# Edge convolution: gather indices copied on the Pool engine between its indirect DMAs, in place of the Vector copies and the filler iota

A Trainium2 kernel in raw Bass, reviewed for correctness before it was run.

## The reference

~~~python
import numpy as np
import jax
import jax.numpy as jnp
def _softmax(x, axis=-1):
    return jax.nn.softmax(x, axis=axis)
def _gelu(x):
    return jax.nn.gelu(x, approximate=True)
def _silu(x):
    return jax.nn.silu(x)
def _sigmoid(x):
    return jax.nn.sigmoid(x)
def _layernorm(x, axis=-1, eps=1e-05):
    m = jnp.mean(x, axis=axis, keepdims=True)
    v = jnp.var(x, axis=axis, keepdims=True)
    return (x - m) / jnp.sqrt(v + eps)
def _scatter_add(tgt, idx, src, axis=0):
    return tgt.at[idx].add(src)
def _segment_sum(src, seg, n):
    return jax.ops.segment_sum(src, seg, n)
kernel_name = 'mk_gnn_resnorm_d4_gnn_r16_1fafc5'
def setup_inputs(seed: int=0):
    np.random.seed(seed)
    _w = jnp.asarray
    def _rec_inputs():
        import jax
        import jax.numpy as jnp
        _gk = jax.random.key(seed)
        x = -0.0001006 + 1 * jax.random.normal(jax.random.fold_in(_gk, 1), (3125, 96), jnp.float32)
        _s = jax.random.randint(jax.random.fold_in(_gk, 2), (25000,), 0, 3125, jnp.int32)
        _d = jax.random.randint(jax.random.fold_in(_gk, 3), (25000,), 0, 3125, jnp.int32)
        _loop = jnp.arange(3125, dtype=jnp.int32)
        src = jnp.concatenate([_s, _d, _loop])
        dst = jnp.concatenate([_d, _s, _loop])
        _o = jnp.argsort(dst, stable=True)
        src = src[_o]
        dst = dst[_o]
        edge_attr_32 = 0.000196303 + 1.00016 * jax.random.normal(jax.random.fold_in(_gk, 11), (53125, 32), jnp.float32)
        return (x, src, dst, edge_attr_32)
    x, src, dst, edge_attr_32 = _rec_inputs()
    def _L0_gnn_setup():
        import jax, jax.numpy as jnp
        import numpy as np
        N_NODES = 3125
        N_FEAT = 96
        N_EDGES = 50000
        K_HOPS = 2
        key = jax.random.key(seed)
        k1, k2 = jax.random.split(key)
        x = jax.random.normal(k1, (N_NODES, N_FEAT), dtype=jnp.float32)
        edge_index = jax.random.randint(k2, (2, N_EDGES), 0, N_NODES, dtype=jnp.int64)
        return {'x': x, 'edge_index': edge_index}
    _L0_gnn_all = _L0_gnn_setup()
    _L0_gnn_in = {k: v for k, v in _L0_gnn_all.items() if k in ()}
    del _L0_gnn_all
    def _L1_gnn_setup():
        import jax, jax.numpy as jnp
        import numpy as np
        N, E = (3125, 50000)
        DIN = DOUT = 96
        DE = 32
        def _egnn_conv(x, src, dst, edge_attr, W_msg, W_edge, W_root, b):
            msg = x[src] @ W_msg + edge_attr @ W_edge
            agg = jax.ops.segment_max(msg, dst, num_segments=x.shape[0])
            agg = jnp.where(jnp.isneginf(agg), 0.0, agg)
            return agg + x @ W_root + b
        key = jax.random.key(seed)
        ks = jax.random.split(key, 10)
        rn = lambda k, sh, sc: jax.random.normal(k, sh, jnp.float32) * sc
        return {'X': rn(ks[0], (N, DIN), 1.0), 'edge_index': jax.random.randint(ks[1], (2, E), 0, N, jnp.int32), 'edge_attr': rn(ks[2], (E, DE), 1.0), 'W1_msg': rn(ks[3], (DIN, DOUT), DIN ** (-0.5)), 'W1_edge': rn(ks[4], (DE, DOUT), DE ** (-0.5)), 'W1_root': rn(ks[5], (DIN, DOUT), DIN ** (-0.5)), 'b1': jnp.zeros((DOUT,), jnp.float32), 'W2_msg': rn(ks[6], (DOUT, DOUT), DOUT ** (-0.5)), 'W2_edge': rn(ks[7], (DE, DOUT), DE ** (-0.5)), 'W2_root': rn(ks[8], (DOUT, DOUT), DOUT ** (-0.5)), 'b2': jnp.zeros((DOUT,), jnp.float32)}
    _L1_gnn_all = _L1_gnn_setup()
    _L1_gnn_in = {k: v for k, v in _L1_gnn_all.items() if k in ('W1_msg', 'W1_edge', 'W1_root', 'b1', 'W2_msg', 'W2_edge', 'W2_root', 'b2')}
    del _L1_gnn_all
    def _L2_gnn_setup():
        import jax, jax.numpy as jnp
        import numpy as np
        K = 16
        ALPHA = 0.1
        key = jax.random.key(seed)
        k1, k2 = jax.random.split(key)
        N, E, D = (3125, 50000, 96)
        x = jax.random.normal(k1, (N, D), dtype=jnp.float32)
        edge_index = jax.random.randint(k2, (2, E), 0, N, dtype=jnp.int64)
        return {'x': x, 'edge_index': edge_index}
    _L2_gnn_all = _L2_gnn_setup()
    _L2_gnn_in = {k: v for k, v in _L2_gnn_all.items() if k in ()}
    del _L2_gnn_all
    def _L3_gnn_setup():
        import jax, jax.numpy as jnp
        import numpy as np
        from jax.ops import segment_sum
        N_NODES = 3125
        N_EDGES = 50000
        D_IN = 96
        D_OUT = 96
        EPS = 1e-05
        def _gcn_conv(x, row, col, n, W, b):
            ones = jnp.ones(row.shape[0], dtype=x.dtype)
            deg = segment_sum(ones, col, num_segments=n)
            dinv = jnp.where(deg > 0, jax.lax.rsqrt(deg), 0.0)
            norm = dinv[row] * dinv[col]
            xw = x @ W
            msg = xw[row] * norm[:, None]
            return segment_sum(msg, col, num_segments=n) + b
        key = jax.random.key(seed)
        ks = jax.random.split(key, 9)
        return {'x': jax.random.normal(ks[0], (N_NODES, D_IN), dtype=jnp.float32), 'edge_index': jax.random.randint(ks[1], (2, N_EDGES), 0, N_NODES, dtype=jnp.int64), 'W1': jax.random.normal(ks[2], (D_IN, D_IN), dtype=jnp.float32) / np.sqrt(D_IN), 'b1': jax.random.normal(ks[3], (D_IN,), dtype=jnp.float32) * 0.1, 'gn_weight': 1.0 + 0.1 * jax.random.normal(ks[4], (D_IN,), dtype=jnp.float32), 'gn_bias': 0.1 * jax.random.normal(ks[5], (D_IN,), dtype=jnp.float32), 'gn_mean_scale': 1.0 + 0.1 * jax.random.normal(ks[6], (D_IN,), dtype=jnp.float32), 'W2': jax.random.normal(ks[7], (D_IN, D_OUT), dtype=jnp.float32) / np.sqrt(D_IN), 'b2': jax.random.normal(ks[8], (D_OUT,), dtype=jnp.float32) * 0.1}
    _L3_gnn_all = _L3_gnn_setup()
    _L3_gnn_in = {k: v for k, v in _L3_gnn_all.items() if k in ('W1', 'b1', 'gn_weight', 'gn_bias', 'gn_mean_scale', 'W2', 'b2')}
    del _L3_gnn_all
    return {'x': x, 'src': src, 'dst': dst, 'edge_attr_32': edge_attr_32, 'L1_gnn_W1_msg': _L1_gnn_in['W1_msg'], 'L1_gnn_W1_edge': _L1_gnn_in['W1_edge'], 'L1_gnn_W1_root': _L1_gnn_in['W1_root'], 'L1_gnn_b1': _L1_gnn_in['b1'], 'L1_gnn_W2_msg': _L1_gnn_in['W2_msg'], 'L1_gnn_W2_edge': _L1_gnn_in['W2_edge'], 'L1_gnn_W2_root': _L1_gnn_in['W2_root'], 'L1_gnn_b2': _L1_gnn_in['b2'], 'L3_gnn_W1': _L3_gnn_in['W1'], 'L3_gnn_b1': _L3_gnn_in['b1'], 'L3_gnn_gn_weight': _L3_gnn_in['gn_weight'], 'L3_gnn_gn_bias': _L3_gnn_in['gn_bias'], 'L3_gnn_gn_mean_scale': _L3_gnn_in['gn_mean_scale'], 'L3_gnn_W2': _L3_gnn_in['W2'], 'L3_gnn_b2': _L3_gnn_in['b2']}
def reference(x, src, dst, edge_attr_32, L1_gnn_W1_msg, L1_gnn_W1_edge, L1_gnn_W1_root, L1_gnn_b1, L1_gnn_W2_msg, L1_gnn_W2_edge, L1_gnn_W2_root, L1_gnn_b2, L3_gnn_W1, L3_gnn_b1, L3_gnn_gn_weight, L3_gnn_gn_bias, L3_gnn_gn_mean_scale, L3_gnn_W2, L3_gnn_b2):
    import jax
    import jax.numpy as jnp
    def _L0_gnn_ref(x, edge_index):
        import jax, jax.numpy as jnp
        import numpy as np
        N_NODES = 3125
        N_FEAT = 96
        N_EDGES = 50000
        K_HOPS = 2
        N = x.shape[0]
        loops = jnp.arange(N, dtype=edge_index.dtype)
        src = jnp.concatenate([edge_index[0], loops])
        dst = jnp.concatenate([edge_index[1], loops])
        ew = jnp.ones(src.shape[0], dtype=x.dtype)
        deg = jax.ops.segment_sum(ew, dst, num_segments=N)
        deg_inv_sqrt = jnp.where(deg > 0, jax.lax.rsqrt(deg), jnp.zeros_like(deg))
        norm = deg_inv_sqrt[src] * ew * deg_inv_sqrt[dst]
        def hop(h):
            return jax.ops.segment_sum(norm[:, None] * h[src], dst, num_segments=N)
        h = x
        for _ in range(K_HOPS):
            h = hop(h)
        return h
    def _L1_gnn_ref(X, edge_index, edge_attr, W1_msg, W1_edge, W1_root, b1, W2_msg, W2_edge, W2_root, b2):
        import jax, jax.numpy as jnp
        import numpy as np
        N, E = (3125, 50000)
        DIN = DOUT = 96
        DE = 32
        def _egnn_conv(x, src, dst, edge_attr, W_msg, W_edge, W_root, b):
            msg = x[src] @ W_msg + edge_attr @ W_edge
            agg = jax.ops.segment_max(msg, dst, num_segments=x.shape[0])
            agg = jnp.where(jnp.isneginf(agg), 0.0, agg)
            return agg + x @ W_root + b
        src, dst = (edge_index[0], edge_index[1])
        c1 = jax.nn.leaky_relu(_egnn_conv(X, src, dst, edge_attr, W1_msg, W1_edge, W1_root, b1))
        c2 = jax.nn.leaky_relu(_egnn_conv(c1, src, dst, edge_attr, W2_msg, W2_edge, W2_root, b2))
        return c2
    def _L2_gnn_ref(x, edge_index):
        import jax, jax.numpy as jnp
        import numpy as np
        K = 16
        ALPHA = 0.1
        N = x.shape[0]
        loop = jnp.arange(N, dtype=edge_index.dtype)
        row = jnp.concatenate([edge_index[0], loop])
        col = jnp.concatenate([edge_index[1], loop])
        deg = jax.ops.segment_sum(jnp.ones_like(col, dtype=x.dtype), col, num_segments=N)
        deg_inv_sqrt = jnp.where(deg > 0, jax.lax.rsqrt(jnp.maximum(deg, 1e-30)), 0.0)
        norm = (deg_inv_sqrt[row] * deg_inv_sqrt[col])[:, None]
        h = x
        for _ in range(K):
            h_neighbors = jax.ops.segment_sum(norm * h[row], col, num_segments=N)
            h = (1.0 - ALPHA) * h_neighbors + ALPHA * x
        return h
    def _L3_gnn_ref(x, edge_index, W1, b1, gn_weight, gn_bias, gn_mean_scale, W2, b2):
        import jax, jax.numpy as jnp
        import numpy as np
        from jax.ops import segment_sum
        N_NODES = 3125
        N_EDGES = 50000
        D_IN = 96
        D_OUT = 96
        EPS = 1e-05
        def _gcn_conv(x, row, col, n, W, b):
            ones = jnp.ones(row.shape[0], dtype=x.dtype)
            deg = segment_sum(ones, col, num_segments=n)
            dinv = jnp.where(deg > 0, jax.lax.rsqrt(deg), 0.0)
            norm = dinv[row] * dinv[col]
            xw = x @ W
            msg = xw[row] * norm[:, None]
            return segment_sum(msg, col, num_segments=n) + b
        n = x.shape[0]
        loops = jnp.arange(n, dtype=edge_index.dtype)
        row = jnp.concatenate([edge_index[0], loops])
        col = jnp.concatenate([edge_index[1], loops])
        h = _gcn_conv(x, row, col, n, W1, b1)
        mean = jnp.mean(h, axis=0)
        hc = h - gn_mean_scale * mean
        var = jnp.mean(hc * hc, axis=0)
        h = gn_weight * hc * jax.lax.rsqrt(var + EPS) + gn_bias
        h = jax.nn.relu(h)
        return _gcn_conv(h, row, col, n, W2, b2)
    edge_index = jnp.stack([src, dst])
    x = _layernorm(x + _L0_gnn_ref(x, edge_index), axis=-1)
    x = _layernorm(x + _L1_gnn_ref(x, edge_index, edge_attr_32, L1_gnn_W1_msg, L1_gnn_W1_edge, L1_gnn_W1_root, L1_gnn_b1, L1_gnn_W2_msg, L1_gnn_W2_edge, L1_gnn_W2_root, L1_gnn_b2), axis=-1)
    x = _layernorm(x + _L2_gnn_ref(x, edge_index), axis=-1)
    x = _layernorm(x + _L3_gnn_ref(x, edge_index, L3_gnn_W1, L3_gnn_b1, L3_gnn_gn_weight, L3_gnn_gn_bias, L3_gnn_gn_mean_scale, L3_gnn_W2, L3_gnn_b2), axis=-1)
    return x
_drawn_inputs = setup_inputs
def setup_inputs(seed=0):
    import zlib
    import numpy as np
    out = dict(_drawn_inputs(seed))
    spreads = {'L1_gnn_b1': (0.0, 0.1), 'L1_gnn_b2': (0.0, 0.267)}
    factors = {}
    for name, (base, spread) in spreads.items():
        noise = np.random.default_rng([zlib.crc32(name.encode()), seed]).standard_normal(out[name].shape)
        drawn = base * np.exp(spread * noise) if base else spread * noise
        out[name] = jnp.asarray(drawn.astype(out[name].dtype))
    for name, factor in factors.items():
        out[name] = (out[name] * factor).astype(out[name].dtype)
    return out
~~~

## The kernel before

This version failed with a data race:

~~~text
RaceCondition: Single-core race (core 0)
WRITE(c1_pause) without proper synchronization with prior op WRITE(c1_pause) which is Pool instruction #203, but this WRITE is only synchronized with Pool instructions through #200.
Prior Instruction I-4693 :  PL Iota out=[dt.float16@c1_pause_set:[[128, 128], [1, 128]]] pattern=[[1, 128]] base=0 channel_multiplier=0 
Current Instruction I-4697 :  PL Iota out=[dt.float16@c1_pause_set:[[128, 128], [1, 128]]] pattern=[[1, 128]] base=0 channel_multiplier=0 
~~~

Parts that the change does not touch are left out, as marked.

~~~python
import concourse.bass as bass
from concourse import mybir
from contextlib import ExitStack, contextmanager
F32 = mybir.dt.float32
F16 = mybir.dt.float16
BF16 = mybir.dt.bfloat16
I32 = mybir.dt.int32
ALU = mybir.AluOpType
ACT = mybir.ActivationFunctionType
X_AXIS = mybir.AxisListType.X
N, F, E = 3125, 96, 53125
P = 125
T = N // P
C = E // P
SRC_MID = N // 2
YS = 16.0
LO = 2048.0
NEG = -3.0e38
MAGIC = 1.5 * 2.0 ** 23
K = 128
W = 25
S = P // W
NW = N // W
WK = -(-E // (NW * K))
WIN = WK * K
HOTW = T * W + 1
ATW = N + 3
BLK = 4
BANK = 512
G = 5
GE = G * P
HB = 5
EPS = 1e-5
ET = 128
NE_T = 416
EP = NE_T * ET
CH = 104
GT = 4
GW = GT * ET
IT = 16
N_IT = NE_T // IT
FROM_POOL = 11
CHUNKS = (range(0, 5), range(5, 9), range(9, 13), range(13, 17), range(17, 21), range(21, 25))
NC = len(CHUNKS)
RING = 2 * max(len(r) for r in CHUNKS)
AE = 4 * 32
NPREP = 25
PREP = 32 * E // (P * NPREP)
# ... lines 49 to 56 left out
def phase_semaphores(nc):
    made = []
    def sem(name):
        made.append(nc.alloc_semaphore(name=name))
# ... lines 61 to 64 left out
def build(nc, x, src, dst, src_cols, ea_t, w, out):
    top = ExitStack()
    with top:
        def keep(name, shape, dt):
            return top.enter_context(nc.sbuf_tensor(name, shape, dt))
        def sem(name):
            return top.enter_context(nc.semaphore(name))
# ... lines 72 to 80 left out
        ev_d = nc.dram_tensor("edge_values", (E + WIN, 3), F32).ap()
        mask_d = nc.dram_tensor("segment_mask", (1, EP), BF16).ap()
        src_d = nc.dram_tensor("sources", (1, EP), F16).ap()
        y_d = nc.dram_tensor("messages", (N, 2 * F), F16).ap()
        root_d = nc.dram_tensor("root_parked", (P, T, F), F32).ap()
        scan_d = nc.dram_tensor("running_max", (EP, F), F32).ap()
# ... lines 87 to 92 left out
        ctx["ea_d"] = nc.dram_tensor("attr_halves", (2, 32, E), F16).ap()
# ... lines 94 to 99 left out
        with ExitStack() as st:
            y1 = st.enter_context(nc.sbuf_tensor("y1", [P, T, 2 * F], F16))
            node_product(ctx, "c1w", xs, "W1_msg", "W1_root", "b1", y16=y1)
            edge_conv(ctx, "c1", "W1_edge", y1)
        with ExitStack() as st:
            y2 = st.enter_context(nc.sbuf_tensor("y2", [P, T, 2 * F], F16))
            with ExitStack() as s2:
                c1 = s2.enter_context(nc.sbuf_tensor("c1", [P, T, F], F32))
# ... lines 108 to 110 left out
        with ExitStack() as st:
            c2 = st.enter_context(nc.sbuf_tensor("c2", [P, T, F], F32))
            conv_result(ctx, "c2r", c2, xs)
        with ExitStack() as st:
# ... lines 115 to 120 left out
            hops(ctx, "g2", hs, h, 1.0, 0.0, 0, 1, bias="g_b2", norm=xs, out=out)
def bc(ap, n):
    return ap.unsqueeze(2).to_broadcast([ap.shape[0], ap.shape[1], n])
def node_view(dram):
    return dram.rearrange("(t p) f -> p t f", p=P)
def build_counts(c, src, dst, xs, x):
    nc = c["nc"]
    with ExitStack() as st:
        def sb(name, shape, dt):
            return st.enter_context(nc.sbuf_tensor(name, shape, dt))
# ... lines 131 to 136 left out
def edge_values(c, st, src, dst, tab, xs, x):
    nc, sem, ident = c["nc"], c["sem"], c["ident"]
    def sb(name, shape, dt):
        return st.enter_context(nc.sbuf_tensor(name, shape, dt))
# ... lines 141 to 160 left out
    ps = st.enter_context(nc.psum_tensor("hist_ps", [128, BANK], F32))
    ps2 = st.enter_context(nc.psum_tensor("start_ps", [128, BANK], F32))
    ps3 = st.enter_context(nc.psum_tensor("index_ps", [128, BANK], F32))
# ... lines 164 to 169 left out
    with nc.Block() as block:
        @block.sync
        def _(sp):
# ... lines 173 to 176 left out
            for i in range(GT):
                rows = min(CH, E // ET - i * CH)
                sp.dma_start(by_tile[0:rows, i, :], src[i * CH * ET:(i * CH + rows) * ET].rearrange("(t p) -> t p", p=ET)).then_inc(s_cols, 16)
            sp.dma_start(by_tile[E // ET % CH:E // ET % CH + 1, GT - 1, 0:E % ET],
                         src[E // ET * ET:E].rearrange("(o p) -> o p", o=1)).then_inc(s_cols, 16)
            sp.wait_ge(s_ev, 1)
            sp.dma_start(ev_flat[0:3 * E].rearrange("(p c) -> p c", p=P), ev[:, :, :].rearrange("p c a -> p (c a)")).then_inc(s_store, 16)
# ... lines 184 to 196 left out
        def _(pool):
            pool.memset(pv[:, :], -1).then_inc(s_iota, 1)
            pool.memset(by_tile, 0).then_inc(s_zero, 1)
            pool.iota(i25[:, :], pattern=[[1, T]], base=0, channel_multiplier=0,
                      allow_small_or_imprecise_dtypes=True).then_inc(s_iota, 1)
            pool.iota(pidx[:, :], pattern=[[0, 1]], base=0, channel_multiplier=1,
                      allow_small_or_imprecise_dtypes=True).then_inc(s_iota, 1)
            pool.iota(fidx[:, :], pattern=[[1, K]], base=0, channel_multiplier=0,
                      allow_small_or_imprecise_dtypes=True).then_inc(s_iota, 1)
            pool.iota(tab["iota"][:, :], pattern=[[1, HOTW]], base=0, channel_multiplier=0,
                      allow_small_or_imprecise_dtypes=True).then_inc(s_iota, 1)
            pool.iota(tab["wbase"][:, :], pattern=[[W, NW]], base=0, channel_multiplier=0,
                      allow_small_or_imprecise_dtypes=True).then_inc(s_iota, 1)
        @block.vector
        def _(v):
# ... lines 212 to 285 left out
def table_rounds(c, st, sem, tab):
    nc, at, iota, wbase, start_i = c["nc"], c["at"], tab["iota"], tab["wbase"], tab["start_i"]
    def sb(name, shape, dt):
        return st.enter_context(nc.sbuf_tensor(name, shape, dt))
# ... lines 290 to 295 left out
    ps = st.enter_context(nc.psum_tensor("count_ps", [128, 3, 2, BANK], F32))
    ps_deg = st.enter_context(nc.psum_tensor("deg_ps", [128, BANK], F32))
# ... lines 298 to 302 left out
    FIRST = BLK * P
    POOL_WINDOW = 2
    STEPS = 5
# ... lines 306 to 314 left out
    def edges_from(first):
        return c["ev_d"][bass.ds(first, WIN), :].rearrange("(p k) a -> p (k a)", p=K)
    def key_steps(v, edges, base, k_out, l_out, tmp):
        yield (lambda: v.tensor_tensor(k_out, edges[0], base, ALU.subtract),
               lambda: v.tensor_tensor(tmp, edges[2], base, ALU.subtract))
# ... lines 320 to 323 left out
    with nc.Block() as block:
# ... lines 325 to 341 left out
        def _(pool):
            pool.sem_inc(s_bank, S)
            pool.sem_inc(s_flush, S)
            load(pool, POOL_WINDOW, POOL_WINDOW)
            def tile(t, more):
                if more:
                    load_next(pool, POOL_WINDOW, t + 1)
# ... lines 349 to 357 left out
        def _(v):
# ... lines 359 to 362 left out
            def step(now):
                for make in now:
                    last = make()
                last.then_inc(s_step, 1)
            def tile(t, more):
                v.wait_ge(s_step, STEPS * t + STEPS)
                v.wait_ge(s_low, S * t + 1)
# ... lines 370 to 424 left out
    with nc.Block() as block:
# ... lines 426 to 441 left out
        def _(v):
            def on_round(r):
                v.tensor_scalar(start[:, 0:NW], start[:, 0:NW], float(WIN), float(E), ALU.add, ALU.min).then_inc(s_round, 1)
                v.wait_ge(s_round, 2 * r + 1)
                v.tensor_copy(start_i[:, :], start[:, 0:NW]).then_inc(s_round, 1)
# ... lines 447 to 488 left out
def degrees(c):
    nc, sem, at, ident = c["nc"], c["sem"], c["at"], c["ident"]
    with ExitStack() as st:
        def sb(name, shape, dt):
            return st.enter_context(nc.sbuf_tensor(name, shape, dt))
# ... lines 494 to 497 left out
        ps2 = st.enter_context(nc.psum_tensor("end_ps", [128, BANK], F32))
        flat = at[:, :, :].rearrange("p t d -> p (t d)")
        def diagonals(eng, tiles):
            for k in tiles:
                a = flat[:, k * (ATW + P):k * (ATW + P) + P]
                eng.tensor_tensor(a, a, ident[0:P, 0:P], ALU.add)
        s_tri, s_sq, s_ch, s_end, s_iota, s_root = (sem(f"d_{n}") for n in ("tri", "sq", "chain", "end", "iota", "root"))
        with nc.Block() as block:
            @block.gpsimd
            def _(pool):
                pool.iota(pidx[:, :], pattern=[[0, 1]], base=0, channel_multiplier=1,
                          allow_small_or_imprecise_dtypes=True).then_inc(s_iota, 1)
                pool.iota(fidx[:, :], pattern=[[1, P]], base=0, channel_multiplier=0,
                          allow_small_or_imprecise_dtypes=True).then_inc(s_iota, 1)
                diagonals(pool, range(T // 2 + 3, T))
            @block.tensor
            def _(pe):
                pe.wait_ge(s_tri, 1)
                pe.matmul(ps2[0:P, 0:T], tri[:, :], deg[:, :], start=True, stop=False)
                pe.matmul(ps2[0:P, 0:T], one_row[:, :], c["start_f"][:, :], start=False, stop=True).then_inc(s_end, 1)
            @block.scalar
            def _(act):
# ... lines 520 to 545 left out
def hop_state(c, st, tag, teleports=True):
    nc = c["nc"]
    def sb(name, shape, dt):
        return st.enter_context(nc.sbuf_tensor(f"{tag}_{name}", shape, dt))
# ... lines 550 to 558 left out
class AttrHalves:
    def __init__(self, c, st, tag):
        def sb(name, dt):
            return st.enter_context(c["nc"].sbuf_tensor(f"{tag}_{name}", [P, 2, PREP], dt))
# ... lines 563 to 567 left out
    def sync(self, sp):
# ... lines 569 to 578 left out
        for k in range(2):
            sp.wait_ge(self.s_stored[k], 32 * len(range(k, NPREP, 2)))
    def scalar(self, act, n):
        act.wait_ge(self.s_raw[n % 2], 16 * (n // 2) + 16)
# ... lines 583 to 591 left out
class RowNorm:
    def __init__(self, c, st, tag, xs, sq, n=G):
# ... lines 594 to 596 left out
        self.mean, self.var, self.y, self.e = (
            st.enter_context(nc.sbuf_tensor(f"{tag}_{k}", [P, n], F32)) for k in ("mean", "var", "y", "e"))
# ... lines 599 to 625 left out
def hops(c, tag, h, x0, keep, teleport, pairs, tail, norm=None, bias=None, out=None, halves=None):
# ... lines 627 to 629 left out
    NG = T // G
    with ExitStack() as st:
        ps = st.enter_context(nc.psum_tensor(f"{tag}_ps", [128, HB, BANK], F32))
# ... lines 633 to 636 left out
        b_sb = st.enter_context(nc.sbuf_tensor(f"{tag}_bias", [P, F], F32)) if bias else None
# ... lines 638 to 646 left out
        with nc.Block() as block:
# ... lines 648 to 675 left out
            def _(act):
                for g in range(NG):
                    gs = slice(g * G, (g + 1) * G)
                    act.wait_ge(s_pre, g + 1)
                    act.activation(u[0][:, gs, 0:F], uf[:, gs, :], ACT.Copy, scale=1.0 / LO).then_inc(s_prehi, 1)
                if xa is not None:
                    act.activation(xa, uf[:, :, :], ACT.Copy, scale=teleport).then_inc(s_prehi, 1)
                act.wait_ge(s_cl, 1)
                def one(hop, t, n, last_hop):
# ... lines 685 to 687 left out
                    act.activation(clo[:, b, :], ps[0:P, b, F:2 * F], ACT.Copy, scale=cl[:, t:t + 1]).then_inc(s_clo, 1)
                    if not last_hop:
                        if xa is not None:
                            act.wait_ge(s_uf, n)
                        else:
                            act.wait_ge(s_w, n + HB)
                        act.activation(u[(hop + 1) % 2][:, t, 0:F], uf[:, t, :], ACT.Copy, scale=1.0 / LO).then_inc(s_hi, 1)
# ... lines 695 to 700 left out
            def _(v):
# ... lines 702 to 714 left out
                v.wait_ge(s_cl, 1)
                v.wait_ge(s_prehi, NG + 1 if xa is not None else NG)
                if bias:
                    v.wait_ge(s_b, 16)
# ... lines 719 to 725 left out
                def one(hop, t, n, last_hop):
# ... lines 727 to 730 left out
                    v.wait_ge(s_w, n + HB)
                    if xa is not None:
                        v.tensor_tensor(uf[:, t, :], uf[:, t, :], xa[:, t, :], ALU.add).then_inc(s_uf, 1)
                    if not last_hop:
                        v.wait_ge(s_hi, n)
                        v.scalar_tensor_tensor(u[(hop + 1) % 2][:, t, F:2 * F], u[(hop + 1) % 2][:, t, 0:F], -LO,
                                               uf[:, t, :], ALU.mult, ALU.add).then_inc(s_u, 1)
                    elif t % G == G - 1:
                        if xa is not None:
                            v.wait_ge(s_uf, n)
                        finish(t // G)
                program(v, one)
def node_product(c, tag, xs, w1, w2=None, bias=None, hs=None, graph_norm=False, y16=None, conv=None):
    nc, sem, ident = c["nc"], c["sem"], c["ident"]
    m = 2 * F if w2 else F
    per = 2 if w2 else G
    turns = [range(i, min(i + BLK, T)) for i in range(0, T, BLK)]
    batches = [range(i, min(i + per, T)) for i in range(0, T, per)]
    kk = F + 1 if w2 else F
    with ExitStack() as st:
        def sb(name, shape, dt=F32):
            return st.enter_context(nc.sbuf_tensor(f"{tag}_{name}", shape, dt))
        wc = sb("w", [kk, m])
        xt = sb("xt", [kk, N]) if w2 else hs["wide"][0:F, :]
        y = y16 if w2 else hs["uf"]
        root = conv.root if conv else sb("root", [P, T, F]) if w2 else None
        par = sb("par", [F, 3]) if graph_norm else None
        part = sb("part", [F, 2 * len(turns)]) if graph_norm else None
        col = sb("col", [F, 8]) if graph_norm else None
        junk = hs["u"][0] if graph_norm else None
        pt = st.enter_context(nc.psum_tensor(f"{tag}_pt", [128, 3, BANK], F32))
        py = st.enter_context(nc.psum_tensor(f"{tag}_py", [128, 4, BANK], F32))
# ... lines 763 to 765 left out
        NT = len(turns)
        def of(r, width):
            b = r.start // per
            return py[0:P, b % 4, 0:len(r) * m].rearrange("p (t f) -> p t f", f=m)[:, :, width]
        def groups_before(b):
            return -(-min(T, (-(-batches[b].stop // BLK) + 1) * BLK) // G)
        with nc.Block() as block:
            @block.sync
            def _(sp):
# ... lines 775 to 777 left out
                if graph_norm:
                    with nc.allow_non_contiguous_dma(reason="vectors of F values, one to a partition"):
                        for i, name in enumerate(("gn_weight", "gn_bias", "gn_scale")):
                            sp.dma_start(par[:, i:i + 1], c["w"][name].rearrange("(f o) -> f o", o=1)).then_inc(s_w, 16)
                if w2:
                    sp.dma_start(wc[0:F, F:m], c["w"][w2]).then_inc(s_w, 16)
                    sp.dma_start(wc[F:kk, F:m], c["w"][bias].rearrange("(o f) -> o f", o=1)).then_inc(s_w, 16)
                    yv, rv = node_view(c["y_d"]), c["root_d"]
                    cuts = [0, 6, 12, 18, 22, T]
                    for a, b in zip(cuts, cuts[1:]):
                        sp.wait_ge(s_o, -(-b // per))
                        sp.dma_start(yv[:, a:b, :], y[:, a:b, :]).then_inc(s_st, 16)
                        sp.dma_start(rv[:, a:b, :], root[:, a:b, :]).then_inc(s_st, 16)
                    sp.wait_ge(s_st, 32 * (len(cuts) - 1))
            @block.tensor
            def _(pe):
                def turn(i):
# ... lines 795 to 800 left out
                    last.then_inc(s_t, 1)
                for i in range(NT if graph_norm else 2):
                    turn(i)
                pe.wait_ge(s_w, n_w)
                if w2:
                    pe.wait_ge(s_scaled, 3)
                if graph_norm:
                    pe.wait_ge(s_n, NT + 1)
                done = NT if graph_norm else 2
                for b, r in enumerate(batches):
                    while done < NT and r.stop > (done - 1) * BLK:
                        turn(done)
                        done += 1
                    if not graph_norm:
                        pe.wait_ge(s_c, (r.stop - 1) // BLK + 1)
                    if b >= 4:
                        pe.wait_ge(s_o, b - 3)
                    for j, t in enumerate(r):
                        last = pe.matmul(py[0:P, b % 4, j * m:(j + 1) * m], xt[:, t * P:(t + 1) * P], wc[:, :],
                                         start=True, stop=True)
                    last.then_inc(s_y, 1)
            @block.scalar
            def _(act):
                def copy(i):
                    r = turns[i]
                    act.wait_ge(s_t, i + 1)
                    a = dict(accum_out=part[:, i:i + 1]) if graph_norm else {}
                    act.activation(xt[0:F, r.start * P:r.stop * P], pt[0:F, i % 3, 0:len(r) * P], ACT.Copy, **a).then_inc(s_c, 1)
                if graph_norm:
                    for i in range(NT):
                        copy(i)
                    act.wait_ge(s_m, 1)
                    for i, r in enumerate(turns):
                        act.activation(junk[0:F, :, :].rearrange("p t f -> p (t f)")[:, r.start * P:r.stop * P],
                                       xt[0:F, r.start * P:r.stop * P], ACT.Square, bias=col[:, 0:1],
# ... lines 836 to 839 left out
                    act.activation(xt[0:F, :], xt[0:F, :], ACT.Relu, bias=col[:, 5:6], scale=col[:, 4:5]).then_inc(s_n, 1)
                elif not w2:
                    for i in range(NT):
                        copy(i)
                if w2:
                    done = 0
                    for b, r in enumerate(batches):
                        while done < NT and r.stop + 2 * per > done * BLK:
                            copy(done)
# ... lines 849 to 856 left out
            def _(v):
# ... lines 858 to 873 left out
                    v.wait_ge(s_m, 3)
                    ch(v.reciprocal(col[:, 3:4], col[:, 2:3]))
                    newton(v, ch, col[:, 3:4], col[:, 6:7], col[:, 1:2])
                    ch(v.tensor_tensor(col[:, 4:5], col[:, 3:4], par[:, 0:1], ALU.mult))
                    v.scalar_tensor_tensor(col[:, 5:6], col[:, 0:1], col[:, 4:5], par[:, 1:2], ALU.mult, ALU.add).then_inc(s_m, 1)
                group = 0
                for b, r in enumerate(batches):
                    while conv and group < groups_before(b):
                        conv.vector(v, ch, group)
                        group += 1
                    if w2:
                        v.wait_ge(s_hi, b + 1)
                        v.tensor_tensor(y[:, r.start:r.stop, F:m], of(r, slice(0, F)), y[:, r.start:r.stop, 0:F], ALU.subtract)
                        v.tensor_copy(root[:, r.start:r.stop, :], of(r, slice(F, m))).then_inc(s_o, 1)
                    else:
                        v.wait_ge(s_y, b + 1)
                        v.tensor_copy(y[:, r.start:r.stop, :], of(r, slice(0, F))).then_inc(s_o, 1)
def edge_conv(c, tag, w_edge, y):
    nc, ident, ident16, ea_d = c["nc"], c["ident"], c["ident16"], c["ea_d"]
    idx_all = c["idx_all"]
    TAKEN = IT - FROM_POOL
    TE = TAKEN * ET
    NB = -(-TAKEN // 2)
    HALF = RING // 2
    last_it = N_IT - 1
    LEFT = E - (EP - GW)
    LEFT_TAKEN = E - (EP - TE)
    by_dma = [[j for j in range(GT) if g * GT + j < FROM_POOL] for g in range(GT)]
    with ExitStack() as st:
        sem = st.enter_context(phase_semaphores(nc))
        def sb(name, shape, dt):
            return st.enter_context(nc.sbuf_tensor(f"{tag}_{name}", shape, dt))
        gat = sb("gathered", [ET, IT, 2 * F], F16)
        idx = sb("idx", [ET, GT, GT], I32)
        pause = sb("pause", [128, 128], F16)
        scanned = sb("scanned", [F, 2, GW], F32)
        attr = sb("attr", [AE, 2, GW], F16)
        mk = sb("mask", [F, 2, GW], BF16)
        back = sb("back", [ET, 2, GT * F], F32)
        wf = back[:, 0, 0:F]
        we = sb("we", [AE, F], F16)
        srcs = sb("srcs", [P, TE], F16)
        off = sb("offset_srcs", [P, TE], F16)
        hot = sb("hot", [P, RING, TE], F16)
        lane = sb("lane", [P, 1], F32)
        msg = st.enter_context(nc.psum_tensor(f"{tag}_msg", [128, 2, BANK], F32))
        acc = st.enter_context(nc.psum_tensor(f"{tag}_taken", [128, NB, BANK], F32))
        tr = st.enter_context(nc.psum_tensor(f"{tag}_tr", [128, 2, BANK], F32))
        s_w, s_wf, s_we, s_init, s_zero, s_idx, s_msg, s_scan, s_tr, s_back, s_gate, s_srcs, s_off, s_hot, s_took, s_evac = (
            sem(f"{tag}_{n}") for n in ("w", "wf", "we", "init", "zero", "idx", "msg", "scan", "tr", "back", "gate", "srcs",
                                        "off", "hot", "took", "evac"))
        s_gat = [sem(f"{tag}_gat{g}") for g in range(GT)]
        s_ea, s_mk, s_st = ([sem(f"{tag}_{n}{k}") for k in range(2)] for n in ("ea", "mk", "st"))
        scan_v = c["scan_d"].rearrange("(g j p) f -> g p j f", j=GT, p=ET)
        halves_v = ea_d.rearrange("h r e -> (h r) e")
        with nc.Block() as block:
            @block.sync
            def _(sp):
                def load_srcs(i, width):
                    sp.wait_ge(s_off, i + 1)
                    sp.sem_inc(s_gate, 1)
                    sp.dma_start(srcs[:, 0:width], c["src_d"][:, bass.ds(i * (IT * ET) + FROM_POOL * ET, width)]
                                 .to_broadcast([P, width])).then_inc(s_srcs, 16)
                def load_group(i, g, width):
                    n = i * GT + g
                    k = g % 2
                    sp.wait_ge(s_msg, n + (GT - 1))
                    sp.sem_inc(s_gate, 1)
                    for q in (0, AE // 2):
                        sp.dma_start(attr[q:q + AE // 2, k, 0:width], halves_v[:, bass.ds(n * GW, width)]).then_inc(s_ea[k], 16)
                    sp.wait_ge(s_scan, n + (GT - 1))
                    sp.sem_inc(s_gate, 1)
                    sp.dma_start(mk[:, k, 0:width], c["mask_d"][:, bass.ds(n * GW, width)].to_broadcast([F, width])).then_inc(s_mk[k], 16)
                for k in range(4):
                    sp.dma_start(wf[32 * k:32 * k + 32, :], c["w"][w_edge]).then_inc(s_w, 16)
                load_srcs(0, TE)
                with sp.Fori(0, last_it - 1) as i:
                    load_srcs(i + 1, TE)
                    for g in range(GT):
                        load_group(i, g, GW)
                load_srcs(last_it, LEFT_TAKEN)
                with sp.Fori(last_it - 1, last_it) as i:
                    for g in range(GT):
                        load_group(i, g, GW)
                for g in range(GT):
                    load_group(last_it, g, LEFT if g == GT - 1 else GW)
            @block.gpsimd
            def _(pool):
                for s in (s_msg, s_scan, s_tr, s_back):
                    pool.sem_inc(s, GT)
                pool.sem_inc(s_off, 1)
                for s in s_st:
                    pool.sem_inc(s, 16)
                pool.iota(lane[:, :], pattern=[[0, 1]], base=0, channel_multiplier=-1,
                          allow_small_or_imprecise_dtypes=True).then_inc(s_init, 1)
                with pool.Fori(0, N_IT) as i:
                    for g in range(GT):
                        if not by_dma[g]:
                            continue
                        n = i * GT + g
                        pool.wait_ge(s_msg, n + 1)
                        pool.wait_ge(s_idx, i * len([b for b in by_dma if b]) + (g + 1))
                        pool.sem_inc(s_gate, 1)
                        for j in by_dma[g]:
                            pool.indirect_dma_start(
                                out=gat[:, g * GT + j, :], out_offset=None, in_=c["y_d"],
                                in_offset=bass.IndirectOffsetOnAxis(ap=idx[:, g, j:j + 1], axis=0),
                            ).then_inc(s_gat[g], 16)
                            pool.iota(pause[:, :], pattern=[[1, 128]], base=0, channel_multiplier=0,
                                      allow_small_or_imprecise_dtypes=True)
            @block.tensor
            def _(pe):
                def messages(i, g):
                    n = i * GT + g
                    k = g % 2
                    pe.wait_ge(s_scan, n + (GT - 1))
                    pe.wait_ge(s_ea[k], 64 * i + 32 * (g // 2) + 32)
                    pe.matmul(msg[0:F, k, :], we[:, :], attr[:, k, :], start=True, stop=False)
                    if by_dma[g]:
                        pe.wait_ge(s_gat[g], 16 * len(by_dma[g]) * i + 16 * len(by_dma[g]))
                    if len(by_dma[g]) < GT:
                        pe.wait_ge(s_evac, i + 1)
                    for j in range(GT):
                        to, row = msg[0:F, k, j * ET:(j + 1) * ET], gat[:, g * GT + j, :]
                        pe.matmul(to, row[:, 0:F], ident16[:, :], start=False, stop=False)
                        last = pe.matmul(to, row[:, F:2 * F], ident16[:, :], start=False, stop=(j == GT - 1))
                    last.then_inc(s_msg, 1)
                def take(i, h):
                    if h == 0:
                        pe.wait_ge(s_evac, i)
                    pe.wait_ge(s_hot, i * NC + h + 1)
                    for k, t in enumerate(CHUNKS[h]):
                        for j in range(TAKEN):
                            last = pe.matmul(acc[:, j // 2, j % 2 * (2 * F):(j % 2 + 1) * (2 * F)],
                                             hot[:, h % 2 * HALF + k, j * ET:(j + 1) * ET], y[:, t, :],
                                             start=(t == 0 and j % 2 == 0), stop=(t == T - 1), skip_group_check=True)
                    last.then_inc(s_took, 1)
                def turn_back(i, g):
                    n = i * GT + g
                    pe.wait_ge(s_back, n + (GT - 1))
                    pe.wait_ge(s_scan, n + (GT + 1))
                    for j in range(GT):
                        last = pe.transpose(tr[0:ET, g % 2, j * F:(j + 1) * F], scanned[0:F, g % 2, j * ET:(j + 1) * ET], ident[0:F, 0:F])
                    last.then_inc(s_tr, 1)
                def body(i, more):
                    messages(i, 0)
                    if more:
                        take(i + 1, 0)
                        take(i + 1, 1)
                    messages(i, 1)
                    turn_back(i, 0)
                    if more:
                        take(i + 1, 2)
                        take(i + 1, 3)
                    messages(i, 2)
                    turn_back(i, 1)
                    messages(i, 3)
                    if more:
                        take(i + 1, 4)
                    turn_back(i, 2)
                    if more:
                        take(i + 1, 5)
                    turn_back(i, 3)
                pe.wait_ge(s_we, 2)
                pe.sem_inc(s_evac, 1)
                for h in range(NC):
                    take(0, h)
                with pe.Fori(0, last_it) as i:
                    body(i, True)
                body(last_it, False)
            @block.vector
            def _(v):
                def one_hots(i, h, took=None):
                    v.wait_ge(s_off, i + 2)
                    if took is not None:
                        v.wait_ge(s_took, took)
                    for k, t in enumerate(CHUNKS[h]):
                        last = v.tensor_scalar(hot[:, h % 2 * HALF + k, :], off[:, :], float(t * P - SRC_MID), None, ALU.is_equal)
                    last.then_inc(s_hot, 1)
                def scan(i, g):
                    n = i * GT + g
                    k = g % 2
                    v.wait_ge(s_mk[k], 32 * i + 16 * (g // 2) + 16)
                    v.wait_ge(s_tr, n + (GT - 1))
                    v.wait_ge(s_scan, n + GT)
                    v.wait_ge(s_msg, n + (GT + 1))
                    v.tensor_tensor_scan(scanned[0:F, k, :], mk[:, k, :], msg[0:F, k, :],
                                         scanned[0:F, 1 - k, GW - 1:GW], ALU.add, ALU.max).then_inc(s_scan, 1)
                def next_indices(i, g):
                    v.tensor_copy(idx[:, g, :], idx_all[:, bass.ds((i + 1) * IT + g * GT, GT)]).then_inc(s_idx, 1)
                def body(i, more, further):
                    scan(i, 0)
                    if more:
                        next_indices(i, 0)
                        one_hots(i + 1, 2, (i + 1) * NC + 1)
                        one_hots(i + 1, 3, (i + 1) * NC + 2)
                    scan(i, 1)
                    if more:
                        next_indices(i, 1)
                        one_hots(i + 1, 4, (i + 1) * NC + 3)
                    scan(i, 2)
                    if more:
                        next_indices(i, 2)
                        one_hots(i + 1, 5, (i + 1) * NC + 4)
                    scan(i, 3)
                    if further:
                        one_hots(i + 2, 0, (i + 1) * NC + 5)
                        one_hots(i + 2, 1, (i + 1) * NC + 6)
                v.memset(scanned[0:F, 1, GW - 1:GW], 0.0).then_inc(s_zero, 1)
                v.wait_ge(s_zero, 1)
                for g in range(GT):
                    if by_dma[g]:
                        v.tensor_copy(idx[:, g, :], idx_all[:, g * GT:(g + 1) * GT]).then_inc(s_idx, 1)
                v.wait_ge(s_w, 64)
                v.tensor_scalar(wf[:, :], wf[:, :], YS, None, ALU.mult).then_inc(s_wf, 1)
                v.wait_ge(s_wf, 1)
                v.tensor_copy(we[:, :], wf[:, :]).then_inc(s_we, 1)
                v.wait_ge(s_we, 1)
                v.tensor_tensor(we[64:AE, :], wf[64:AE, :], we[64:AE, :], ALU.subtract).then_inc(s_we, 1)
                for h in range(NC):
                    one_hots(0, h, h - 1 if h >= 2 else None)
                one_hots(1, 0, NC - 1)
                one_hots(1, 1, NC)
                with v.Fori(0, last_it - 1) as i:
                    body(i, True, True)
                with v.Fori(last_it - 1, last_it) as i:
                    body(i, True, False)
                body(last_it, False, False)
            @block.scalar
            def _(act):
                def offset_srcs(i):
                    act.wait_ge(s_srcs, 16 * i + 16)
                    act.activation(off[:, :], srcs[:, :], ACT.Identity, bias=lane[:, 0:1]).then_inc(s_off, 1)
                def evacuate(i):
                    act.wait_ge(s_took, i * NC + NC)
                    act.wait_ge(s_msg, i * GT + GT)
                    for b in range(NB):
                        n = min(2, TAKEN - 2 * b)
                        last = act.activation(gat[:, FROM_POOL + 2 * b:FROM_POOL + 2 * b + n, :],
                                              acc[:, b, 0:n * 2 * F].rearrange("p (j f) -> p j f", f=2 * F), ACT.Copy)
                    last.then_inc(s_evac, 1)
                def send_back(i, g):
                    n = i * GT + g
                    act.wait_ge(s_st[g % 2], 32 * i + 16 * (g // 2) + 16)
                    act.wait_ge(s_tr, n + (GT + 1))
                    act.activation(back[:, g % 2, :], tr[0:ET, g % 2, 0:GT * F], ACT.Copy, scale=1.0 / YS).then_inc(s_back, 1)
                    act.wait_ge(s_back, n + (GT + 1))
                    act.dma_start(scan_v[bass.ds(n, 1), :, :, :].rearrange("o p j f -> (o p) j f"),
                                  back[:, g % 2, :].rearrange("p (j f) -> p j f", f=F)).then_inc(s_st[g % 2], 16)
                def body(i, more, further):
                    send_back(i, 0)
                    send_back(i, 1)
# ... lines 1126 to 1128 left out
                    send_back(i, 2)
                    if more:
                        evacuate(i + 1)
                    send_back(i, 3)
# ... lines 1133 to 1137 left out
                evacuate(0)
                with act.Fori(0, last_it - 1) as i:
                    body(i, True, True)
                with act.Fori(last_it - 1, last_it) as i:
                    body(i, True, False)
                body(last_it, False, False)
                for k in range(2):
                    act.wait_ge(s_st[k], 16 * 2 * N_IT + 16)
class ConvResult:
    def __init__(self, c, st, tag, res):
        self.c, self.res = c, res
        self.root = st.enter_context(c["nc"].sbuf_tensor(f"{tag}_root", [P, T, F], F32))
        self.s_maxima = [c["sem"](f"{tag}_maxima{g}") for g in range(T // G)]
        self.s_root, self.s_ready = c["sem"](f"{tag}_root"), c["sem"](f"{tag}_ready")
    def gpsimd(self, pool):
        for t in range(T):
            pool.indirect_dma_start(out=self.res[:, t, :], out_offset=None, in_=self.c["scan_d"],
                                    in_offset=bass.IndirectOffsetOnAxis(ap=self.c["end_idx"][:, t:t + 1], axis=0),
                                    ).then_inc(self.s_maxima[t // G], 16)
    def sync(self, sp):
        sp.dma_start(self.root[:, :, :], self.c["root_d"]).then_inc(self.s_root, 16)
    def vector(self, v, ch, g):
# ... lines 1160 to 1163 left out
        ch(v.tensor_tensor(root, root, res, ALU.add))
        ch(v.scalar_tensor_tensor(res, root, 0.01, root, ALU.mult, ALU.max))
        v.sem_inc(self.s_ready, 1)
def conv_result(c, tag, res, norm):
    nc, sem = c["nc"], c["sem"]
    with ExitStack() as st:
        conv = ConvResult(c, st, tag, res)
        s_ch = sem(f"{tag}_ch")
        sq = st.enter_context(nc.sbuf_tensor(f"{tag}_sq", [P, G, F], F32))
# ... lines 1173 to 1190 left out
_WEIGHTS = {"W1_msg": "L1_gnn_W1_msg", "W1_edge": "L1_gnn_W1_edge", "W1_root": "L1_gnn_W1_root", "b1": "L1_gnn_b1",
# ... lines 1192 to 1194 left out
def kernel(**inputs):
    import numpy as np
    import concourse.bacc as bacc
    from concourse.bass_utils import run_bass_kernel_spmd
    nc = bacc.Bacc("TRN2", target_bir_lowering=False, num_devices=1)
    src = np.asarray(inputs["src"])
    arrays = {
# ... lines 1202 to 1209 left out
    aps = {n: nc.dram_tensor("in_" + n, a.shape, mybir.dt.from_np(a.dtype), kind="ExternalInput").ap()
           for n, a in arrays.items()}
    out = nc.dram_tensor("out_x", (N, F), F32, kind="ExternalOutput").ap()
# ... lines 1213 to 1216 left out
~~~

## The change

The change removes the scratch `pause` tile that Pool rewrote after every gather. Useful work now separates the indirect DMAs: Pool copies the next group's index columns from `idx_all` into `idx`, one group ahead, so Vector no longer does that job. Waits on `s_msg` and `s_idx` are moved so that each index column is rewritten only after the gather that read it has been consumed. The last trip is peeled off so that no indices beyond the final trip are fetched.

~~~diff
--- before.py
+++ after.py
@@ -897,16 +897,16 @@
     HALF = RING // 2
     last_it = N_IT - 1
     LEFT = E - (EP - GW)
     LEFT_TAKEN = E - (EP - TE)
-    by_dma = [[j for j in range(GT) if g * GT + j < FROM_POOL] for g in range(GT)]
+    by_dma = [list(range(g * GT, min(g * GT + GT, FROM_POOL))) for g in range(-(-FROM_POOL // GT))]
+    from_dma = [min(GT, max(0, FROM_POOL - g * GT)) for g in range(GT)]
     with ExitStack() as st:
         sem = st.enter_context(phase_semaphores(nc))
         def sb(name, shape, dt):
             return st.enter_context(nc.sbuf_tensor(f"{tag}_{name}", shape, dt))
         gat = sb("gathered", [ET, IT, 2 * F], F16)
-        idx = sb("idx", [ET, GT, GT], I32)
-        pause = sb("pause", [128, 128], F16)
+        idx = sb("idx", [ET, IT], I32)
         scanned = sb("scanned", [F, 2, GW], F32)
         attr = sb("attr", [AE, 2, GW], F16)
         mk = sb("mask", [F, 2, GW], BF16)
         back = sb("back", [ET, 2, GT * F], F32)
@@ -965,34 +965,43 @@
                 for s in s_st:
                     pool.sem_inc(s, 16)
                 pool.iota(lane[:, :], pattern=[[0, 1]], base=0, channel_multiplier=-1,
                           allow_small_or_imprecise_dtypes=True).then_inc(s_init, 1)
-                with pool.Fori(0, N_IT) as i:
-                    for g in range(GT):
-                        if not by_dma[g]:
-                            continue
+                def copy_index(i, j):
+                    pool.tensor_copy(idx[:, j:j + 1], idx_all[:, bass.ds(i * IT + j, 1)]).then_inc(s_idx, 1)
+                def body(i, more):
+                    for g, tiles in enumerate(by_dma):
+                        after = by_dma[g + 1] if g + 1 < len(by_dma) else by_dma[0]
+                        after_i = i if g + 1 < len(by_dma) else i + 1
                         n = i * GT + g
-                        pool.wait_ge(s_msg, n + 1)
-                        pool.wait_ge(s_idx, i * len([b for b in by_dma if b]) + (g + 1))
+                        pool.wait_ge(s_msg, n + 2 if g + 1 < len(by_dma) else i * GT + GT + 1)
+                        pool.wait_ge(s_idx, i * FROM_POOL + tiles[-1] + 1)
                         pool.sem_inc(s_gate, 1)
-                        for j in by_dma[g]:
+                        share = [after[k::len(tiles)] for k in range(len(tiles))]
+                        for j, copies in zip(tiles, share):
                             pool.indirect_dma_start(
-                                out=gat[:, g * GT + j, :], out_offset=None, in_=c["y_d"],
-                                in_offset=bass.IndirectOffsetOnAxis(ap=idx[:, g, j:j + 1], axis=0),
+                                out=gat[:, j, :], out_offset=None, in_=c["y_d"],
+                                in_offset=bass.IndirectOffsetOnAxis(ap=idx[:, j:j + 1], axis=0),
                             ).then_inc(s_gat[g], 16)
-                            pool.iota(pause[:, :], pattern=[[1, 128]], base=0, channel_multiplier=0,
-                                      allow_small_or_imprecise_dtypes=True)
+                            if more or after_i is i:
+                                for k in copies:
+                                    copy_index(after_i, k)
+                for j in by_dma[0]:
+                    copy_index(0, j)
+                with pool.Fori(0, last_it) as i:
+                    body(i, True)
+                body(last_it, False)
             @block.tensor
             def _(pe):
                 def messages(i, g):
                     n = i * GT + g
                     k = g % 2
                     pe.wait_ge(s_scan, n + (GT - 1))
                     pe.wait_ge(s_ea[k], 64 * i + 32 * (g // 2) + 32)
                     pe.matmul(msg[0:F, k, :], we[:, :], attr[:, k, :], start=True, stop=False)
-                    if by_dma[g]:
-                        pe.wait_ge(s_gat[g], 16 * len(by_dma[g]) * i + 16 * len(by_dma[g]))
-                    if len(by_dma[g]) < GT:
+                    if from_dma[g]:
+                        pe.wait_ge(s_gat[g], 16 * from_dma[g] * i + 16 * from_dma[g])
+                    if from_dma[g] < GT:
                         pe.wait_ge(s_evac, i + 1)
                     for j in range(GT):
                         to, row = msg[0:F, k, j * ET:(j + 1) * ET], gat[:, g * GT + j, :]
                         pe.matmul(to, row[:, 0:F], ident16[:, :], start=False, stop=False)
@@ -1058,33 +1067,25 @@
                     v.wait_ge(s_scan, n + GT)
                     v.wait_ge(s_msg, n + (GT + 1))
                     v.tensor_tensor_scan(scanned[0:F, k, :], mk[:, k, :], msg[0:F, k, :],
                                          scanned[0:F, 1 - k, GW - 1:GW], ALU.add, ALU.max).then_inc(s_scan, 1)
-                def next_indices(i, g):
-                    v.tensor_copy(idx[:, g, :], idx_all[:, bass.ds((i + 1) * IT + g * GT, GT)]).then_inc(s_idx, 1)
                 def body(i, more, further):
                     scan(i, 0)
                     if more:
-                        next_indices(i, 0)
                         one_hots(i + 1, 2, (i + 1) * NC + 1)
                         one_hots(i + 1, 3, (i + 1) * NC + 2)
                     scan(i, 1)
                     if more:
-                        next_indices(i, 1)
                         one_hots(i + 1, 4, (i + 1) * NC + 3)
                     scan(i, 2)
                     if more:
-                        next_indices(i, 2)
                         one_hots(i + 1, 5, (i + 1) * NC + 4)
                     scan(i, 3)
                     if further:
                         one_hots(i + 2, 0, (i + 1) * NC + 5)
                         one_hots(i + 2, 1, (i + 1) * NC + 6)
                 v.memset(scanned[0:F, 1, GW - 1:GW], 0.0).then_inc(s_zero, 1)
                 v.wait_ge(s_zero, 1)
-                for g in range(GT):
-                    if by_dma[g]:
-                        v.tensor_copy(idx[:, g, :], idx_all[:, g * GT:(g + 1) * GT]).then_inc(s_idx, 1)
                 v.wait_ge(s_w, 64)
                 v.tensor_scalar(wf[:, :], wf[:, :], YS, None, ALU.mult).then_inc(s_wf, 1)
                 v.wait_ge(s_wf, 1)
                 v.tensor_copy(we[:, :], wf[:, :]).then_inc(s_we, 1)
~~~

## The check

The check is the build for the chip, then a run in the instruction-level simulator with its race detector on. The run must end, and the outputs must be finite and agree with the reference within bounds. The ways it can end:

A. it passes
B. a data race: two accesses to the same memory (SBUF, PSUM or DRAM) that nothing orders, a PSUM bank conflict among them
C. a semaphore race: a wait that different increments can meet, or an increment or clear that is not ordered with a wait and can change what the wait sees
D. deadlock or hang: instructions wait on each other for ever, whether the build finds the cycle, the simulator stops, or the run times out
E. NaN or inf turns up in an output or on the way
F. wrong values: finite, but they differ from the reference by more than the check allows
G. a read of memory that was never written or still holds another tile's data, or an access out of bounds
H. the build refuses the kernel: no space, an operand or instruction that the hardware rules do not allow, or a check of the builder such as low-precision accumulation
I. the chip stops the program with an error

## The review, before the run

**Changed code**

- Lists: with FROM_POOL = 11, `by_dma` is [0..3], [4..7], [8..10] and `from_dma` is [4, 4, 3, 0]. The PE waits on `s_gat` keep their old totals (64, 64 and 48 per trip).
- `s_idx` counts: 4 copies come before the loop.
  - Group 0 adds 4, group 1 adds 3, and group 2 adds 4 for the next trip, split as [0,3],[1],[2].
  - The waits `i * FROM_POOL + tiles[-1] + 1` ask for 11i+4, 11i+8 and 11i+11, and each is met by copies already issued.
  - The total is 4 + 26·7 + 25·4 = 286, equal to the last wait. `after_i is i` stops the final trip from fetching trip 26.
- `idx` rewritten while a gather reads it: `s_msg` starts at 4.
  - Group 0 waits for 4i+2, so messages (i-1, 1) are done.
  - Group 1 waits for 4i+3, so messages (i-1, 2) are done.
  - Group 2 waits for 4i+5, so messages (i, 0) are done.
  - Each of those messages waited for the gathers whose indices are about to be overwritten.
- Two copies to one column: the `s_idx` wait at the head of each group covers the previous trip's copy. The old race on `pause` is gone with the tile.
- `gat` rows from DMA: the new `s_msg` waits are stronger than before, so the previous reader has finished.
- Deadlock: Pool group 2 needs messages (i, 0), which need only group 0's gathers, issued earlier in the same trip. No cycle found.
- Bounds and dtype: the largest column read is 25·16+10 = 410 of 416. The values are small node numbers, so a Pool copy is exact.

**Code this check now reaches**

Scan, attribute, mask, transpose and store waits were counted against their starting increments, and all are exact: `s_scan`, `s_tr`, `s_back`, `s_st`, `s_ea`, `s_mk`. The `s_hot` and `s_took` halves of the one-hot ring are exact too.

`s_evac` is not. PE runs `pe.sem_inc(s_evac, 1)`, and each `evacuate` adds one more, so after evacuate(i) the value is i+2.

- `take(i, 0)` waits `pe.wait_ge(s_evac, i)`. Take(1, 0) needs only 1, which PE's own increment gives. It restarts `acc` with `start=True` while ACT's evacuate(0) may still read those banks. `acc` has a single copy.
- `messages` waits `pe.wait_ge(s_evac, i + 1)`. For i = 0 the initial increment already meets this, so nothing on `s_evac` orders PE's read of `gat[:, 11, :]` after ACT's write.

Other edges do not close this.

- Take(1, 0) also waits on `s_hot`, which leads back through `s_off` to offset_srcs(1). That likely precedes evacuate(0) on ACT, in the unseen ACT lines; Vector needs it before its loop.
- `turn_back(i, 0)` needs send_back (i-1, 2), and ACT issues that before evacuate(i).
- On the last trip no take follows. Messages (25, 2) wait for 26, which evacuate(24) reaches, yet they read what evacuate(25) writes.

Timing gives little cover at the start. Between take(0, 5) and take(1, 0), PE has only messages(0, 0), nine matmuls or about 1 µs. ACT needs three PSUM copies, also somewhat over 1 µs.

The Trainium skill's PSUM page says that TensorE and ScalarE touching the same bank and quadrant at once is an error even on disjoint columns. A happens-before check would report `acc` or `gat` in trip 0. The previous run stopped on `pause` at the second gather, before any of this was exercised.

The doubt that remains is that the unseen ACT lines, or a lenient detector joining whatever increments had landed, could hide it.

**Least trust:** `pe.sem_inc(s_evac, 1)` against the two `s_evac` waits.

**Chances:** A 37%, B 51%, C 3%, D 2%, E 1%, F 2%, G 2%, H 2%, I 0%.

Forecast: B

## The result

The version failed with a data race.

~~~text
PsumBankConflict: PSUM bank conflict (core 0): PE WRITE(c1_taken) and the earlier Activation READ(c1_taken) both use PSUM bank 2, partitions 0-31, and nothing orders them: the earlier instruction is Activation instruction #390 and engine PE is only synchronized with Activation instructions through #389. Two engines may not access one 2048-byte PSUM bank within the same 32-partition quadrant at the same time, reads included and whether or not their bytes overlap (here partitions 0-127 on Activation and 0-127 on PE): the bank is one single-ported RAM per partition and the hardware does not arbitrate. On trn2 the NEFF runs to completion and NRT reports TRAINIUM_NC_ERROR_TYPE_PSUM_COLLISION (NRT_EXEC_COMPLETED_WITH_ERR, code 1004), a colliding read can return corrupted data and a colliding Activation or DVE write is mostly dropped; measured for every pairing of a PE write, an Activation read or write and a DVE read or write in one block, clean across quadrants and across banks. Order the two with a semaphore wait, or put them on different banks. (neuron-cc's scheduler fences such pairs, in a pass concourse does not run; Tile serializes the accesses to each PSUM bank.)
Prior Instruction I-5578 : ACT Activation wait:S[c1_msg]>=4 out=[dt.float16@c1_gathered_set+2112:[[3072, 128], [1, 384]]] in=[dt.float32@c1_taken_set:[[1536, 128], [1, 384]], 0, 1, 0] func=ActivationFunctionType.Copy 
Current Instruction I-5044 :  PE Matmult wait:S[c1_hot]>=R[PE_tmp_5041] out=[dt.float32@c1_taken_set:[[1536, 128], [1, 192]]] in=[dt.float16@y1_set:[[4800, 125], [1, 192]], dt.float16@c1_hot_set:[[6400, 125], [1, 128]]] start_tensor_calc=True stop_tensor_calc=False tile_size=(128, 128) tile_position=(0, 0) 
~~~

## The repair

A later version passed the same check. Against the failing version:

~~~diff
--- before.py
+++ after.py
@@ -995,27 +995,27 @@
                 def messages(i, g):
                     n = i * GT + g
                     k = g % 2
                     pe.wait_ge(s_scan, n + (GT - 1))
                     pe.wait_ge(s_ea[k], 64 * i + 32 * (g // 2) + 32)
                     pe.matmul(msg[0:F, k, :], we[:, :], attr[:, k, :], start=True, stop=False)
                     if from_dma[g]:
                         pe.wait_ge(s_gat[g], 16 * from_dma[g] * i + 16 * from_dma[g])
                     if from_dma[g] < GT:
-                        pe.wait_ge(s_evac, i + 1)
+                        pe.wait_ge(s_evac, i + 2)
                     for j in range(GT):
                         to, row = msg[0:F, k, j * ET:(j + 1) * ET], gat[:, g * GT + j, :]
                         pe.matmul(to, row[:, 0:F], ident16[:, :], start=False, stop=False)
                         last = pe.matmul(to, row[:, F:2 * F], ident16[:, :], start=False, stop=(j == GT - 1))
                     last.then_inc(s_msg, 1)
                 def take(i, h):
                     if h == 0:
-                        pe.wait_ge(s_evac, i)
+                        pe.wait_ge(s_evac, i + 1)
                     pe.wait_ge(s_hot, i * NC + h + 1)
                     for k, t in enumerate(CHUNKS[h]):
                         for j in range(TAKEN):
                             last = pe.matmul(acc[:, j // 2, j % 2 * (2 * F):(j % 2 + 1) * (2 * F)],
                                              hot[:, h % 2 * HALF + k, j * ET:(j + 1) * ET], y[:, t, :],
                                              start=(t == 0 and j % 2 == 0), stop=(t == T - 1), skip_group_check=True)
                     last.then_inc(s_took, 1)
                 def turn_back(i, g):
                     n = i * GT + g
~~~

## Which parts matter

Each of these was run through the same check:

- only the part of the repair at lines 1004 to 1004 (from `pe.wait_ge(s_evac, i + 1)`) of the failing version: failed with a data race, as before
- only the part of the repair at lines 1012 to 1012 (from `pe.wait_ge(s_evac, i)`) of the failing version: failed with a data race ("RaceCondition: Single-core race (core 0) / READ(c1_gathered) without proper synchronization with prior op WRITE(c1_gathered) which is Activation instruction #687, but this READ is only synchronized with Activation instructions through #685. / Prior Instruction I-5696 : ACT Activation wait:S[c1_msg]>=104 out=[dt.float16@c1_gathered_set+2112:[[3072, 128], [1, 384]]] in=[dt.float32@c1_taken_set:[[1536, 128], [1, 384]], 0, 1, 0] func=ActivationFunctionType.Copy ")

## Why

**The fault.** `s_evac` starts with a unit that no evacuation produced, and both of its waits leave that unit out.

- PE runs `pe.sem_inc(s_evac, 1)` before its first take.
- Each `evacuate` on Activation adds one more with its last copy, so evacuate(i) brings the count to i + 2.
- `take(i, 0)` rewrites the only copy of `acc`, so it needs evacuate(i-1), a count of i + 1. It waited `pe.wait_ge(s_evac, i)`.
- `messages` reads rows of `gat` that evacuate(i) writes, so it needs i + 2. It waited `pe.wait_ge(s_evac, i + 1)`.

Each wait was therefore met one evacuation early.

**How the message arises.** The Activation instruction waits for `S[c1_msg]>=4`. That is `i * GT + GT` with i = 0, so it belongs to evacuate(0). Its output offset 2112 is 11 · 192, which is the first copy, b = 0, into row `FROM_POOL`. It reads 384 columns of the first bank of `acc`.

The PE matmul writes the first 192 columns of the same bank with its start flag set: t = 0 and j = 0 of a take with h = 0. Its `c1_hot` wait is held in a register, so it sits in the PE loop. It is take(1, 0), on trip 0, because take(2, 0) already waited for 2 and hence for evacuate(0).

Take(1, 0) waited for 1, which PE's own increment gives. Its other wait, `s_hot`, leads back through Vector to `s_off`, which Activation raises before evacuate(0). The tool agrees: PE is synchronized through Activation #389, and the reader is #390.

**The repair.** It raises both waits by one and changes nothing else. The separate runs show that both lines are needed.

- With only line 1004, `take` still waits one too low, and the run fails as before.
- With only line 1012, the run gets past `acc` and fails on `gat`. The Activation write there waits for `S[c1_msg]>=104`, so i = 25 and it is evacuate(25).

In trips 0 to 24 of that second run, PE executes take(i+1, 0) before messages(i, 2). The corrected take waits for i + 2, so program order covers the read. On the last trip `more` is false and no take follows. Messages(25, 2) then relied on its own wait for 26, and 1 + 25 evacuations, the last being evacuate(24), already reach 26.

The repair cures the fault: each wait now asks for the count that the needed evacuation produces. Take(0, 0) now waits for 1, which the initial increment supplies. Removing that increment and keeping the old waits should be equivalent by the arithmetic (not run).

**Lines not involved.** The Pool index copies, the removed `pause` and the new `s_msg` and `s_idx` waits did not cause this. The later version passed with them unchanged. The `s_evac` lines were the same in the earlier version, whose run stopped first on `pause`.

**Not settled.** The evidence does not show how far the two instructions would overlap in time on a chip. It does not show whether the values would differ visibly either.

## On a chip

It would do harm if the two instructions overlap. The Trainium skill's PSUM page says that a TensorE write and a ScalarE read in one bank and quadrant raise `PSUM_COLLISION`, with the run ending in status 1004 and the colliding read returning wrong data. By the code, even without an exact collision, take(1, 0) could overwrite sums that were not yet copied out, and messages(25, 2) on the last trip could read an old row 11 of `gat`; no chip run is shown.

## The review in hindsight

The review was right in letter and in cause. The deciding step was counting the semaphore from its initial increment: "after evacuate(i) the value is i+2". It compared that with both waits and followed the other paths from PE back to Activation to see whether any of them closed the gap.

Both of its predicted sites were confirmed. The full run stopped on `acc` in take(1, 0). The run with only line 1012 stopped on `gat` at evacuate(25), which matches "yet they read what evacuate(25) writes": the review had noted that no take follows on the last trip.

The estimate of about 1 µs against somewhat over 1 µs was not needed, because the tool reports the missing order. There is no real flaw in the argument.

## What to carry to other kernels

When a semaphore is given an initial increment, write down its value after each producer step and compare every wait with that number; here both waits were one too low. Look at the peeled last trip separately, because a wait that is too weak can be covered in the loop by a neighbouring instruction that the last trip leaves out. After a run that stopped early on one race, recheck the unchanged code behind that point, since that run did not exercise it.
